# A change to a kernel

A Trainium2 kernel in raw Bass. Each change is traced through the code before it is run; then its result is given, and at the end why.

## The inputs

From the reference program:

~~~python
kernel_name = 'mk_seq_preln_d1_jaxref_r8_8492e7'
~~~

The reference program's inputs, by name, type and shape:

~~~text
L0_attn_x: float32 [2, 1024, 128]
L0_attn_h_filter: float32 [4, 128]
L0_attn_g_filter: float32 [4, 128]
L0_attn_h_synth: float32 [4, 128]
L0_attn_g_synth: float32 [4, 128]
L0_attn_norm_gamma: float32 [128]
L0_attn_norm_beta: float32 [128]
L0_ffn_gate_w: float32 [16, 128]
L0_ffn_up_w: float32 [16, 512, 128]
L0_ffn_up_b: float32 [16, 512]
L0_ffn_gw: float32 [16, 512, 128]
L0_ffn_gb: float32 [16, 512]
L0_ffn_down_w: float32 [16, 128, 512]
L0_ffn_down_b: float32 [16, 128]
L0_ffn_sh_gate_w: float32 [256, 128]
L0_ffn_sh_up_w: float32 [256, 128]
L0_ffn_sh_down_w: float32 [128, 256]
~~~

## The kernel

This version passes the check below. Parts that the changes do not touch are left out, as marked.

~~~python
from contextlib import ExitStack
import concourse.bass as bass
from concourse import mybir
ALU = mybir.AluOpType
ACT = mybir.ActivationFunctionType
AX = mybir.AxisListType
F32 = mybir.dt.float32
F16 = mybir.dt.float16
BF16 = mybir.dt.bfloat16
I32 = mybir.dt.int32
U32 = mybir.dt.uint32
U16 = mybir.dt.uint16
P = 128
# ... lines 14 to 16 left out
def wavelet_attention_moe(nc, x, packed, weights, shared, down_b, out):
    NB, SEQ, C = x.shape
    TOK = NB * SEQ
    E, _, KINDS, FT, _ = weights.shape
    SHT = shared.shape[1] // KINDS
    CAP = -(-TOK * 2 // E)
    BLK = TOK // 256
    BPB = BLK // NB
    NT = TOK // P
# ... lines 26 to 28 left out
    CH = CAP // P
    BITS = 30
    AHEAD = 11
    BETWEEN = (2, 2, 2, 2, 2, 2, 2, 2, 1, 1, 1, 1, 1, 0, 0, 0)
    LOW = 16
    HI = 16
    ROUND16 = 1.5 * 2 ** 27
    h_rows = nc.dram_tensor("h_rows", [TOK, ROW], F32)
    ctx = ExitStack()
    with ctx:
        ctx.enter_context(nc.allow_low_precision(reason="exact integers"))
        def sb(name, shape, dt=F32):
            return ctx.enter_context(nc.sbuf_tensor(name, shape, dt))
        def sem(name):
            return ctx.enter_context(nc.semaphore(name))
        bank = [ctx.enter_context(nc.psum_tensor(f"bank{i}", [P, 512], F32)) for i in range(8)]
        ident = sb("ident", [P, P])
        same8 = sb("same8", [P, P])
# ... lines 47 to 55 stand in the diff
        taps = consts[:, 0:16]
        gate_wT = consts[:, 16:32]
        biasT = consts[:, 32:160].rearrange("p (k j e) -> p k j e", k=2, j=FT)
# ... lines 59 to 67 left out
        gate_cT = sb("gate_cT", [P, E])
        x1T = sb("x1T", [P, 2, 512])
        logits = sb("logits", [P, 256])
        x_tok = sb("x_tok", [P, NT, C])
        x1 = sb("x1", [P, NT, C])
        hrow = sb("hrow", [P, NT, ROW])
        hT = sb("hT", [P, NT, P])
        wT = sb("wT", [P, E, KINDS, FT, P])
        area = sb("area", [P, 2048 + 4 * 514 + 2 * 516 + 2 * 514 * 2 + 4 * 258])
        at = [0]
        def carve(n, base=None):
            if base is not None:
                at[0] = base
            a = area[:, at[0]:at[0] + n]
            at[0] += n
            return a
        xn_tok = carve(2048, 0).rearrange("p (i c) -> p i c", i=NT)
        xp = carve(4 * 514).rearrange("p (r b n) -> p r b n", r=2, b=NB)
        l1p = carve(2 * 516).rearrange("p (b n) -> p b n", b=NB)
        h1p = carve(2 * 514).rearrange("p (b n) -> p b n", b=NB)
# ... lines 88 to 108 stand in the diff
        flat_hT = hT[:, :, :].rearrange("p i t -> p (i t)")
        flat_hrow = hrow[:, :, :].rearrange("p i t -> p (i t)")
        gath = flat_hT[:, 0:GBUF * CH * ROW].rearrange("p (s c r) -> p s c r", s=GBUF, c=CH)
# ... lines 112 to 115 left out
        junk = sb("junk", [P, 3, 256], BF16)
        sgate = sb("sgate", [P, 2, 512])
        SGB = 1024 // CAP
        sgate_e = sgate[:, :, :].rearrange("p t n -> p (t n)").rearrange("p (s n) -> p s n", n=CAP)
# ... lines 120 to 126 stand in the diff
        mean_var = sb("mean_var", [P, NT, 2])
        var_eps = sb("var_eps", [P, NT])
        rstd = sb("rstd", [P, NT])
        sum_var = sb("sum_var", [P, NT])
        shift = sb("shift", [P, NT])
        cnt = sb("cnt", [P, 8], BF16)
        neg_half8 = sb("neg_half8", [P, P], BF16)
        below = sb("below", [P, 256], BF16)
        search = sb("search", [P, 16])
        sh_hid = sb("sh_hid", [P, 2, 2, 512])
        sh_up = sb("sh_up", [P, 2, 512])
# ... lines 138 to 146 stand in the diff
        s_shw = sem("s_shw")
        s_ident = sem("s_ident")
        s_pool = sem("s_pool")
        s_masks = sem("s_masks")
# ... lines 151 to 202 left out
        s_cnt = sem("s_cnt")
        s_cand = sem("s_cand")
        s_cnta = sem("s_cnta")
        s_tot = sem("s_tot")
# ... lines 207 to 212 left out
        s_shout = sem("s_shout")
        s_base = sem("s_base")
# ... lines 215 to 229 stand in the diff
        s_xsT = sem("s_xsT")
        s_xs = sem("s_xs")
# ... lines 232 to 255 left out
        LAST = NT // 4 - 1
        def group(g):
            return slice(4 * g, 4 * g + 4)
        SUMS = [group(0), group(1), group(2), slice(NT - 4, NT - 2), slice(NT - 2, NT)]
        def psum_t(i):
            return bank[i // 4][:, (i % 4) * P:(i % 4 + 1) * P]
        def tiles(b):
            return slice(b * NT // NB, (b + 1) * NT // NB)
        ROUNDS = [b for b in range(BITS - LOW - 2, -1, -2)] + [b for b in range(LOW - 2, -1, -2)]
# ... lines 265 to 270 stand in the diff
        @block.sync
        def _(sp):
# ... lines 273 to 282 left out
            for e in range(E):
# ... lines 284 to 293 left out
            for n in range(NT // 4):
                if n < LAST - 1:
                    sp.wait_ge(s_base, n + 1)
                else:
                    sp.wait_ge(s_lastbase, n - LAST + 2)
# ... lines 299 to 301 left out
            sp.wait_ge(s_store, 16 * (NT // 4))
            sp.wait_ge(s_scat, 16 * CH * E)
        @block.gpsimd
        def _(pool):
            step = [0]
            def link(ins):
                step[0] += 1
                ins.then_inc(s_pool, 1)
                pool.wait_ge(s_pool, step[0])
            link(pool.memset(ident[:, :], 0.0))
            pool.affine_select(out=ident[:, :], in_=ident[:, :], compare_op=ALU.not_equal, fill=1.0, base=0,
                               pattern=[[-1, P]], channel_multiplier=1).then_inc(s_ident, 1)
# ... lines 314 to 323 left out
            link(pool.memset(same8[:, :], 1.0))
            link(pool.affine_select(out=same8[:, :], in_=same8[:, :], compare_op=ALU.is_ge, fill=0.0, base=0,
# ... lines 326 to 343 stand in the diff
                      allow_small_or_imprecise_dtypes=True).then_inc(s_masks, 1)
            def norm_scale(n):
# ... lines 346 to 348 left out
            def sum_scale(n):
                w = SUMS[n]
                pool.wait_ge(s_sq, n + 1)
                link(pool.tensor_scalar(sum_var[:, w], sum_var[:, w], 1.0, LN_EPS, ALU.mult, ALU.add))
# ... lines 353 to 358 stand in the diff
                last = pool.tensor_tensor(x_tok[:, i, :], x_tok[:, i, :], beta_bc, ALU.add)
            last.then_inc(s_beta, 1)
# ... lines 361 to 375 left out
            for n in range(LAST):
                for t in range(SHT):
# ... lines 378 to 381 left out
                    for k in range(0, 512, 64):
                        last = pool.tensor_tensor(sh_hid[:, n % 2, t, k:k + 64], sh_up[:, t, k:k + 64],
                                                  sgate[:, t, k:k + 64], ALU.mult)
# ... lines 385 to 403 stand in the diff
                    pool.wait_ge(s_scat, 16 * CH * e)
# ... lines 405 to 411 stand in the diff
                gather(*divmod(chunk, CH))
            chunk = AHEAD
            for e in range(E):
                scatter(e)
                for _ in range(BETWEEN[e]):
                    gather(*divmod(chunk, CH))
                    chunk += 1
        def weigh(act, e):
            act.wait_ge(s_eb, e + 1)
            for c in range(CH):
# ... lines 422 to 424 left out
        def _(act):
            def diagonals(dst, src, scales):
                for k, scale in enumerate(scales):
                    last = act.activation(dst[:, k, :], src, ACT.Copy, scale=scale)
# ... lines 429 to 438 left out
            def keep_xp(b, r):
                act.wait_ge(s_xnT, 2 * b + r + 1)
                act.copy(xp[:, r, b, 1:N1 + 1], bank[2 * b + r][:, :]).then_inc(s_xp, 1)
# ... lines 442 to 445 left out
            act.copy(gate_cT[:, :], bank[6][:, 0:E]).then_inc(s_gc, 1)
# ... lines 447 to 457 left out
            act.copy(h1p[:, 0, 1:N1 + 1], bank[4][:, :]).then_inc(s_h1a, 1)
# ... lines 459 to 463 left out
            act.copy(vT[:, :, 0:C], bank[6][:, :].rearrange("p (k c) -> p k c", k=4)).then_inc(s_vT, 1)
            act.wait_ge(s_qvT, 2)
            act.copy(kT[:, :], bank[7][:, :]).then_inc(s_kT, 1)
            diagonals(diag_c[:, 0:5, :], centre[:, :], [tap_sum(0, k) for k in range(5)])
            act.wait_ge(s_attnT, 2)
            act.copy(ap_[:, 1, 1:N2 + 1], bank[7][:, 0:N2]).then_inc(s_apa, 1)
            def keep_odd(b):
                act.wait_ge(s_up2, b + 1)
                act.copy(r1p[:, b, 2:N1 + 2:2], ODD_BANK[b][:, 0:N2]).then_inc(s_r1a, 1)
# ... lines 473 to 485 left out
            def keep_x1T(g):
                act.wait_ge(s_x1Tp, g + 1)
                act.copy(x1T[:, g % 2, :], bank[6 + g % 2][:, :]).then_inc(s_x1T, 1)
            def keep_hT(g):
                act.wait_ge(s_hTp, g + 1)
                act.copy(hT[:, group(g), :].rearrange("p i t -> p (i t)"), bank[6 + g % 2][:, :]).then_inc(s_hT, 1)
# ... lines 492 to 505 left out
            def keep_down(n):
# ... lines 507 to 509 left out
                act.copy(sh_down[:, :], bank[4][:, :]).then_inc(s_shdn, 1)
            def count_third(r):
# ... lines 512 to 514 left out
                act.activation(below[:, :], keys_of(r), ACT.Sign, bias=search[:, 4:5], scale=-1.0,
                               accum_out=cnt[:, 2:3]).then_inc(s_cnta, 1)
            def keep_shared(n, part):
                t, kind = divmod(part, 2)
                if kind:
                    act.wait_ge(s_shu, SHT * n + t + 1)
                    act.copy(sh_up[:, t, :], bank[2 + t][:, :]).then_inc(s_shupe, 1)
# ... lines 522 to 526 left out
            def keep_part(r):
                n, part = divmod(r, PERIOD)
# ... lines 529 to 532 left out
            for r in range(len(ROUNDS)):
                count_third(r)
                if r == 0:
                    act.activation(hrow[:, :, C:ROW].rearrange("p (k r) e -> p k r e", r=2),
                                   logits[:, :].rearrange("p (r e k) -> p k r e", r=2, e=E), ACT.Sigmoid).then_inc(s_hrow, 1)
# ... lines 538 to 542 left out
                if r == PERIOD:
                    features((4 * LAST, 4 * LAST + 1))
                if r == PERIOD + 1:
                    features((4 * LAST + 2,))
                if r == PERIOD + 2:
                    features((4 * LAST + 3,)).then_inc(s_hna, 1)
# ... lines 549 to 556 stand in the diff
                e, j = divmod(q, FT)
                act.wait_ge(s_gu, q + 1)
# ... lines 559 to 564 left out
            weigh(act, E - 1)
        @block.vector
        def _(dve):
            step = [0]
            def link(ins):
                step[0] += 1
                ins.then_inc(s_dve, 1)
                dve.wait_ge(s_dve, step[0])
            def row_stats(n, src):
# ... lines 574 to 578 left out
                link(last)
                for i in range(w.start, w.stop):
                    last = dve.bn_aggr(mean_var[:, i, :], stats[:, i, :])
                link(last)
                dve.tensor_scalar(var_eps[:, w], mean_var[:, w, 1], LN_EPS, None, ALU.add).then_inc(s_stats, 1)
            def norm_shift(n):
                w = norm_tiles_of(n)
                dve.wait_ge(s_rstd, n)
                dve.scalar_tensor_tensor(shift[:, w], mean_var[:, w, 0], -1.0, rstd[:, w], ALU.mult, ALU.mult).then_inc(s_shift, 1)
            def norm_tiles(those, dst, src):
                for i in those:
# ... lines 590 to 596 stand in the diff
            dve.wait_ge(s_const, 16)
            syn = taps[:, 8:16].rearrange("p (f k) -> p f k", f=2)
# ... lines 599 to 606 left out
            for b in range(NB):
                dve.wait_ge(s_xp, 2 * b + 2)
                dst = l1p[:, b, 1:N1 + 1]
                for k, (r, o) in enumerate(PHASE):
                    src = xp[:, r, b, o:o + N1]
                    if k == 0:
                        ins = dve.tensor_scalar(dst, src, taps[:, 0:1], None, ALU.mult)
                    else:
                        ins = dve.scalar_tensor_tensor(dst, src, taps[:, k:k + 1], dst, ALU.mult, ALU.add)
# ... lines 616 to 627 left out
            def high1(k):
                r, o = PHASE[k]
                dst, src = h1p[:, 1, 1:N1 + 1], xp[:, r, 1, o:o + N1]
# ... lines 631 to 647 left out
            dve.wait_ge(s_masks, 1)
# ... lines 649 to 652 left out
            dve.tensor_tensor(kvz[:, :, 0:C], kv[:, :, 0:C],
                              same8[:, :].unsqueeze(1).to_broadcast([P, NB, P]), ALU.mult).then_inc(s_kvm, 1)
# ... lines 655 to 661 left out
            for b in range(NB):
                dve.tensor_tensor(attn_tok[:, b, :, :].rearrange("p t (h d) -> p t h d", d=HEAD),
                                  nd[b][:, :, 0:C].rearrange("p t (h d) -> p t h d", d=HEAD),
                                  rden[:, b, :, :].unsqueeze(3).to_broadcast([P, N2 // P, C // HEAD, HEAD]),
                                  ALU.mult).then_inc(s_attn, 1)
# ... lines 667 to 669 left out
            def finish_even(b):
                dve.wait_ge((s_apv, s_apa)[b], 1)
                dst = r1p[:, b, 1:N1 + 1:2]
                for k, o in TAPS[0]:
                    ins = dve.scalar_tensor_tensor(dst, ap_[:, b, o:o + N2], tap_sum(0, k), dst, ALU.mult, ALU.add)
# ... lines 675 to 690 left out
            def block_out(g):
                for n in (g,) if g < LAST else (3, 4):
                    w = SUMS[n]
                    dve.wait_ge(s_sumrstd, n + 1)
                    if g == LAST:
                        dve.wait_ge(s_sq, LAST + 2)
# ... lines 697 to 719 left out
            dve.wait_ge(s_rstd, norm_no("x1", LAST))
            dve.wait_ge(s_logit, 1)
            dve.tensor_tensor(logits[:, :].rearrange("p (r e k) -> p r e k", r=2, e=E),
                              bank[4][:, 0:256].rearrange("p (r e k) -> p r e k", r=2, e=E),
                              rstd[:, :].rearrange("p (k r) -> p r k", r=2).unsqueeze(2).to_broadcast([P, 2, E, BLK]),
                              ALU.mult).then_inc(s_scaled, 1)
            norm_shift(norm_no("x1", LAST))
            low, high = halves[:, 0, :], halves[:, 1, :]
            thr, reached, cand, base, ktab, found = (search[:, a:b] for a, b in ((0, 1), (1, 2), (2, 5), (5, 8), (8, 11),
# ... lines 729 to 740 left out
            for r, bit in enumerate(ROUNDS):
                unit = 1.0 if r < ROUNDS_HIGH else 2.0 ** -LOW
                for k in range(2):
                    last = dve.tensor_scalar(junk[:, k, :], keys, cand[:, k:k + 1], 0.0, ALU.is_ge, ALU.add,
                                             accum_out=cnt[:, k:k + 1])
                last.then_inc(s_cnt, 1)
# ... lines 747 to 753 left out
                dve.wait_ge(s_tot, r + 1)
                link(dve.tensor_scalar(search[:, 11:14], bank[5][:, 509:512], float(CAP), 0.0, ALU.is_ge, ALU.add,
                                       accum_out=reached))
                if bit:
                    dve.scalar_tensor_tensor(cand, reached.to_broadcast([P, 3]), unit * (1 << bit), base, ALU.mult,
# ... lines 759 to 761 left out
                else:
                    owed = None
                    link(raise_thr(unit * (1 << bit)))
                    link(dve.tensor_scalar(found, thr, 0.5 * unit, None, ALU.add))
                    if keys is high:
                        dve.scalar_tensor_tensor(both, high, found, low1, ALU.subtract, ALU.add)
                        dve.memset(thr, 0.5 * 2.0 ** -LOW)
                        for k in range(3):
                            last = dve.memset(cand[:, k:k + 1], float((k + 1) << ROUNDS[r + 1]) * 2.0 ** -LOW + 0.5 * 2.0 ** -LOW)
# ... lines 771 to 846 stand in the diff
                    dve.wait_ge(s_scat, 16 * CH * (e - 1))
                dve.tensor_tensor(eo[:, e % 2, :, :], bank[3 + e % 2][:, 0:CAP].rearrange("p (c d) -> p c d", c=CH),
                                  down_b_bc[:, e, :].unsqueeze(1).to_broadcast([P, CH, C]), ALU.add).then_inc(s_eb, 1)
            dve.wait_ge(s_db_in, 16)
            for q in range(E * FT):
                e, j = divmod(q, FT)
                dve.wait_ge(s_sil, q + 1)
                if e >= 2:
                    dve.wait_ge(s_dn, e - 1)
                dve.scalar_tensor_tensor(hidden[:, e % 2, j, :], up_bank(q)[:, 0:CAP], biasT[:, 0, j, e:e + 1],
# ... lines 857 to 862 stand in the diff
        @block.tensor
        def _(pe):
            pe.wait_ge(s_ident, 1)
            def stay_warm(n, spare):
                for _ in range(n):
                    pe.matmul(spare[:, 0:P], ident[:, :], ident[:, :], start=True, stop=True)
            stay_warm(18, bank[7])
            pe.wait_ge(s_centre, 1)
            pe.wait_ge(s_const, 16)
            pe.matmul(bank[6][:, 0:E], centre[:, :], gate_wT, start=True, stop=True).then_inc(s_gcp, 1)
            stay_warm(8, bank[7])
            def turn_xn(b, r):
                pe.wait_ge((s_xnv, s_xna)[r], b + 1)
                for k in range(BPB):
                    last = pe.transpose(bank[2 * b + r][:, k * P:(k + 1) * P], xn_tok[:, 2 * (b * BPB + k) + r, :],
                                        ident[:, :])
# ... lines 879 to 892 left out
            def place(n, t):
                blk, par = divmod(4 * n + t, 2)
                return blk // BPB, par, (blk % BPB) * P, bank[n][:, t * P:(t + 1) * P]
            def add_xn(n):
                pe.wait_ge(s_xp, 2 * (n // 2) + 2)
                for t in range(4):
                    b, par, m0, dst = place(n, t)
                    pe.matmul(dst, xp[:, par, b, m0 + 1:m0 + 1 + P], ident[:, :], start=(t == 0), stop=False,
                              is_transpose=True, skip_group_check=True)
            def synth(n, those, band, d0):
                for t in those:
                    b, par, m0, dst = place(n, t)
# ... lines 905 to 981 left out
            def features_T(n):
                pe.wait_ge(s_hna, 1)
                if n == 0:
                    pe.wait_ge(s_x1T, LAST + 1)
# ... lines 986 to 1003 left out
            WARM_1 = 10
            WARM_I, WARM_E, WARM_S, WARM_L, WARM_C = 5, 3, 6, 3, 4
# ... lines 1006 to 1018 left out
            pe.wait_ge(s_masks, 1)
            def count(n):
# ... lines 1021 to 1024 left out
                pe.wait_ge(s_cnt, n)
                pe.matmul(bank[5][:, 509:511], same8_bf[:, :], cnt[:, 0:2], start=False, stop=True,
                          skip_group_check=True).then_inc(s_tot, 1)
            def shared_up(n, t, kind):
                if n:
                    pe.wait_ge((s_shsil, s_shupe)[kind], SHT * (n - 1) + t + 1)
                pe.wait_ge(s_hT, n + 1)
                rhs = hT[:, 4 * n:4 * n + 4, :].rearrange("p i t -> p (i t)")
                pe.matmul(bank[2 * kind + t][:, :], sh_wT[:, 2 * kind + t, :], rhs, start=True,
                          stop=True).then_inc((s_shg, s_shu)[kind], 1)
            def shared_down(n, t):
# ... lines 1036 to 1041 left out
                for k in range(SHT):
                    last = pe.matmul(bank[6 if n == LAST else 4][:, t * P:(t + 1) * P], sh_hid[:, n % 2, k, t * P:(t + 1) * P], sh_wT[:, 4 + k, :],
# ... lines 1044 to 1046 left out
            stay_warm(WARM_C, bank[7])
            pe.wait_ge(s_shw, 16)
            pe.wait_ge(s_score, 1)
            for r in range(len(ROUNDS)):
                count(r + 1)
                n, part = divmod(r, PERIOD)
                if n < LAST and part < 4:
                    shared_up(n, part // 2, part % 2)
                    if n:
                        shared_down(n - 1, part)
                if part == 4:
# ... lines 1058 to 1104 stand in the diff
                    pe.wait_ge(s_xs, e)
                if e == 1:
                    pe.wait_ge(s_rows, 2)
                for c in range(CH):
# ... lines 1109 to 1115 stand in the diff
                pe.wait_ge(s_hid, q + 1)
                if j == 0 and e >= 2:
                    pe.wait_ge(s_eb, e - 1)
                for c in range(CH):
                    last = pe.matmul(bank[3 + e % 2][:, c * P:(c + 1) * P], hidden[:, e % 2, j, c * P:(c + 1) * P],
                                     wT[:, e, 2, j, :], start=(j == 0 and c == 0), stop=(j == FT - 1),
                                     skip_group_check=True)
                if j == FT - 1:
                    last.then_inc(s_dn, 1)
            for q in range(E * FT):
                e, j = divmod(q, FT)
# ... lines 1127 to 1135 left out
                          stop=True).then_inc(s_gu, 1)
                if q == FT:
                    down(q - LAG)
# ... lines 1139 to 1144 stand in the diff
                down(q)
_OUTS = [((2, 1024, 128), 'float32')]
def _laid_out(inputs):
# ... lines 1148 to 1151 left out
    E, F, D = ffn("up_w").shape
    ft, sh = F // 128, ffn("sh_up_w").shape[0] // 128
    bias = [b.reshape(E, ft, 128).transpose(2, 1, 0).reshape(128, ft * E) for b in (ffn("up_b"), ffn("gb"))]
    packed = np.concatenate([attn(n).T for n in ("h_filter", "g_filter", "h_synth", "g_synth")]
                            + [ffn("gate_w").T] + bias
                            + [np.broadcast_to(attn(n), (128, D)) for n in ("norm_gamma", "norm_beta")], axis=1)
    rise = [w.reshape(E, ft, 128, D).transpose(0, 3, 1, 2) for w in (ffn("up_w"), ffn("gw"))]
    fall = ffn("down_w").reshape(E, D, ft, 128).transpose(0, 3, 2, 1)
    weights = np.stack(rise + [fall], axis=2)
# ... lines 1161 to 1181 left out
~~~

## The check

Each version is built for the chip and then run in the instruction-level simulator with its race detector on. The run must end, and the outputs must be finite and agree with the reference within bounds. A version can fail by a data race, a semaphore race, a deadlock, NaN or inf, wrong values, a read of memory that it has not written, or a refusal by the build. The simulator fills memory that was never written with NaN and refuses most reads of bytes that still belong to an earlier tile.

## Change 1, to the kernel above

~~~diff
--- before.py
+++ after.py
@@ -47,9 +47,19 @@
         same8_bf = sb("same8_bf", [P, P], BF16)
         earlier = sb("earlier", [P, P], BF16)
         pick = sb("pick", [P, 8])
-        sel_lo = sb("sel_lo", [HI, P])
+        ones = sb("ones", [P, P])
+        until = sb("until", [P, P], BF16)
+        ahead_of = sb("ahead_of", [P, P], BF16)
+        ident_b = sb("ident_b", [P, P], BF16)
+        lift = sb("lift", [P, P], BF16)
+        pick4 = sb("pick4", [P, 4])
+        part16 = sb("part16", [P, 2, 8])
+        part16q = sb("part16q", [P, 2, 8])
+        by_x8 = sb("by_x8", [P, 8])
+        by_x4 = sb("by_x4", [P, 8])
+        place8 = sb("place8", [P, 2, 8])
+        place4 = sb("place4", [P, 2, 4])
         token_no = sb("token_no", [P, 2 * P], F16)
-        ident_h = sb("ident_h", [P, P], F16)
         digit = sb("digit", [P, HI, 8], F16)
         half_pow = sb("half_pow", [P, NT])
         consts = sb("consts", [P, packed.shape[1]])
@@ -88,21 +98,24 @@
         r1p = carve(2 * 514).rearrange("p (b n) -> p b n", b=NB)
         h2p = carve(2 * 258).rearrange("p (b n) -> p b n", b=NB)
         ap_ = carve(2 * 258).rearrange("p (b n) -> p b n", b=NB)
-        one_hi = carve(2048, 0).bitcast(F16).rearrange("p (n a e) -> p n a e", a=HI, e=8)
-        one_lo = carve(2048).bitcast(F16).rearrange("p (n b e) -> p n b e", b=HI, e=8)
-        sel = carve(5 * 256).rearrange("p (k n) -> p k n", k=5)
+        hi_flat = carve(2048, 0).bitcast(F16)
+        lo_flat = carve(2048).bitcast(F16)
+        GROUPS = ((0, 4), (4, 4), (8, 8))
+        def hot(flat, g):
+            e0, n = GROUPS[g]
+            return flat[:, 256 * e0:256 * (e0 + n)].rearrange("p (i a e) -> p i a e", a=HI, e=n)
+        mask_T = carve(5 * 256)[:, 0:256].bitcast(BF16).rearrange("p (k n) -> p k n", k=2)
         carve(3 * 128)
         low1 = carve(256)
         both = carve(256)
         carve(128)
         slot_y = carve(256)
         slot_s = carve(256)
-        carve(256)
+        carve(272)
         slot_h = carve(256).bitcast(F16).rearrange("p (k n) -> p k n", k=2)
         ext = carve(256)
         score2 = carve(256)
         halves = score2[:, :].bitcast(U16).rearrange("p (n h) -> p h n", h=2)
-        slot_f = score2.bitcast(F16).rearrange("p (k n) -> p k n", k=2)
         xselT = carve(2 * CAP, 4104).rearrange("p (s n) -> p s n", s=2)
         hidden = carve(2 * FT * CAP).rearrange("p (s j n) -> p s j n", s=2, j=FT)
         eo = carve(2 * CH * C).rearrange("p (s c d) -> p s c d", s=2, c=CH)
@@ -120,7 +133,8 @@
         UP_BANKS = [bank[i] for i in (0, 1, 2, 6, 7)]
         def up_bank(q):
             return UP_BANKS[q % len(UP_BANKS)]
-        slots = [bank[i][:, 0:256].rearrange("p (r e k) -> p r k e", r=2, k=BLK) for i in (5, 6)]
+        ranks = [v.rearrange("p (r e k) -> p r k e", r=2, k=BLK) for v in (bank[5][:, 0:256], bank[7][:, 256:512])]
+        LIFT = 4096.0
         def by_token(v):
             return v[:, :].rearrange("p (r k e) -> p r k e", r=2, k=BLK)
         stats = sb("stats", [P, NT, 6])
@@ -138,9 +152,8 @@
         sh_down = sb("sh_down", [P, 512])
         diag_c = sh_hid[:, :, :, :].rearrange("p s t n -> p (s t n)")[:, 0:10 * P].rearrange("p (k c) -> p k c", k=10)
         squares = sh_down[:, :].rearrange("p (t c) -> p t c", t=4)
-        itab = sb("itab", [P, 32])
-        itabT = sb("itabT", [HI, 256])
-        rows = sb("rows", [P, 2, CH, 8], U32)
+        itab = sb("itab", [P, HI])
+        rows = sb("rows", [P, CH, E], U32)
         s_x = [sem(f"s_x{h}") for h in range(2 * NB)]
         s_db_in = sem("s_db_in")
         s_wT = [sem(f"s_wT{e}") for e in range(E)]
@@ -215,15 +228,16 @@
         s_store = sem("s_store")
         s_lasthid = sem("s_lasthid")
         s_lastbase = sem("s_lastbase")
-        s_pos = sem("s_pos")
-        s_posT = sem("s_posT")
-        s_slots = sem("s_slots")
+        s_pick = sem("s_pick")
+        s_mask = sem("s_mask")
+        s_maskT = sem("s_maskT")
+        s_gtT = sem("s_gtT")
+        s_eqT = sem("s_eqT")
+        s_rank = sem("s_rank")
         s_beta = sem("s_beta")
         s_hot = sem("s_hot")
         s_tab = sem("s_tab")
-        s_itab = sem("s_itab")
-        s_itT = sem("s_itT")
-        s_itTe = sem("s_itTe")
+        s_spreadL = sem("s_spreadL")
         s_spread = sem("s_spread")
         s_rows = sem("s_rows")
         s_gath = [sem(f"s_gath{i}") for i in range(GBUF)]
@@ -265,6 +279,11 @@
         PERIOD = 5
         ODD_BANK = (bank[5], bank[4])
         ROUNDS_HIGH = (BITS - LOW) // 2
+        def table_of(g):
+            n = HI * GROUPS[g][1]
+            return (bank[6][0:n, 0:n], bank[7][0:n, 0:n], bank[5][0:n, 384:384 + n])[g]
+        def spread_of(g):
+            return bank[5][:, 256 + 16 * g:256 + 16 * g + CH * GROUPS[g][1]]
         def keys_of(r):
             return halves[:, 1, :] if r < ROUNDS_HIGH else both[:, :]
         block = ctx.enter_context(nc.Block())
@@ -326,18 +345,13 @@
                                     pattern=[[-8, 16], [0, 8]], channel_multiplier=1))
             link(pool.affine_select(out=same8[:, :], in_=same8[:, :], compare_op=ALU.is_ge, fill=0.0, base=7,
                                     pattern=[[8, 16], [0, 8]], channel_multiplier=-1))
-            pool.tensor_copy(ident_h[:, :], ident[:, :])
+            pool.tensor_copy(ident_b[:, :], ident[:, :])
             pool.tensor_copy(same8_bf[:, :], same8[:, :])
             pool.tensor_scalar(neg_half8[:, :], same8[:, :], -0.5, 0.0, ALU.mult, ALU.add)
             pool.memset(cnt[:, 4:6], 0.0)
             pool.memset(cnt[:, 6:7], float(P))
             pool.affine_select(out=earlier[:, :], in_=same8[:, :], compare_op=ALU.is_ge, fill=0.0, base=-1,
                                pattern=[[1, P]], channel_multiplier=-1)
-            link(pool.memset(sel_lo[:, :], 1.0))
-            link(pool.affine_select(out=sel_lo[:, :], in_=sel_lo[:, :], compare_op=ALU.is_ge, fill=0.0, base=0,
-                                    pattern=[[1, P]], channel_multiplier=-8))
-            link(pool.affine_select(out=sel_lo[:, :], in_=sel_lo[:, :], compare_op=ALU.is_ge, fill=0.0, base=7,
-                                    pattern=[[-1, P]], channel_multiplier=8))
             pool.iota(digit[:, :, :], pattern=[[-1, HI], [0, 8]], base=-1, channel_multiplier=0,
                       allow_small_or_imprecise_dtypes=True)
             pool.iota(token_no[:, :], pattern=[[1, 2], [256, BLK], [0, E]], base=0, channel_multiplier=2,
@@ -353,6 +367,38 @@
                 pool.tensor_tensor(sum_var[:, w], sum_var[:, w], half_pow[:, w], ALU.pow).then_inc(s_sumrstd, 1)
             norm_scale(norm_no("x", 0))
             norm_scale(norm_no("x", 1))
+            pool.wait_ge(s_pick, 1)
+            pool.memset(part16[:, :, :], 1.0)
+            pool.memset(part16q[:, :, :], 1.0)
+            link(pool.memset(ones[:, :], 1.0))
+            pool.tensor_tensor(pick4[:, :], pick[:, 0:4], pick[:, 4:8], ALU.add)
+            pool.affine_select(out=until[:, :], in_=ones[:, :], compare_op=ALU.is_ge, fill=0.0, base=0,
+                               pattern=[[1, P]], channel_multiplier=-1)
+            pool.affine_select(out=ahead_of[:, :], in_=ones[:, :], compare_op=ALU.is_ge, fill=0.0, base=-1,
+                               pattern=[[1, P]], channel_multiplier=-1)
+            pool.tensor_scalar(lift[:, :], ident[:, :], LIFT, 0.0, ALU.mult, ALU.add)
+            pool.affine_select(out=part16[:, :, :], in_=part16[:, :, :], compare_op=ALU.is_ge, fill=0.0, base=0,
+                               pattern=[[-64, 2], [-8, 8]], channel_multiplier=1)
+            link(pool.affine_select(out=part16q[:, :, :], in_=part16q[:, :, :], compare_op=ALU.is_ge, fill=0.0, base=0,
+                                    pattern=[[-32, 2], [-4, 8]], channel_multiplier=1))
+            pool.affine_select(out=part16[:, :, :], in_=part16[:, :, :], compare_op=ALU.is_ge, fill=0.0, base=7,
+                               pattern=[[64, 2], [8, 8]], channel_multiplier=-1)
+            pool.affine_select(out=part16q[:, :, :], in_=part16q[:, :, :], compare_op=ALU.is_ge, fill=0.0, base=3,
+                               pattern=[[32, 2], [4, 8]], channel_multiplier=-1)
+            for c in range(2):
+                pool.tensor_copy(place8[:, c, :], pick[:, :])
+                last = pool.tensor_copy(place4[:, c, :], pick4[:, :])
+            link(last)
+            pool.tensor_tensor(by_x8[:, :], part16[:, 0, :], part16[:, 1, :], ALU.add)
+            pool.tensor_tensor(by_x4[:, :], part16q[:, 0, :], part16q[:, 1, :], ALU.add)
+            pool.affine_select(out=place8[:, :, :], in_=place8[:, :, :], compare_op=ALU.is_ge, fill=0.0, base=0,
+                               pattern=[[-64, 2], [0, 8]], channel_multiplier=1)
+            link(pool.affine_select(out=place4[:, :, :], in_=place4[:, :, :], compare_op=ALU.is_ge, fill=0.0, base=0,
+                                    pattern=[[-32, 2], [0, 4]], channel_multiplier=1))
+            pool.affine_select(out=place8[:, :, :], in_=place8[:, :, :], compare_op=ALU.is_ge, fill=0.0, base=63,
+                               pattern=[[64, 2], [0, 8]], channel_multiplier=-1)
+            pool.affine_select(out=place4[:, :, :], in_=place4[:, :, :], compare_op=ALU.is_ge, fill=0.0, base=31,
+                               pattern=[[32, 2], [0, 4]], channel_multiplier=-1).then_inc(s_masks, 1)
             pool.wait_ge(s_xna, NB)
             pool.wait_ge(s_r1v, 1)
             for i in range(8, 12):
@@ -385,19 +431,17 @@
                     last.then_inc(s_shhid, 1)
                 if n:
                     shared_add(n - 1)
-            pool.wait_ge(s_itTe, 1)
-            pool.memset(cnt[:, 7:8], 0.0)
             def gather(e, c):
-                g, k = divmod(e, 8)
-                if e % 8 == 0 and c == 0:
-                    pool.wait_ge(s_rows, g + 1)
+                if c == 0:
+                    for g, (e0, _) in enumerate(GROUPS):
+                        if e == e0:
+                            pool.wait_ge(s_rows, g + 1)
                 if e >= GBUF and c == 0:
                     pool.wait_ge(s_eo, CH * (e - GBUF + 1))
                 pool.indirect_dma_start(out=gath[:, e % GBUF, c, :], out_offset=None, in_=h_rows[:, :],
-                                        in_offset=bass.IndirectOffsetOnAxis(ap=rows[:, g, c, k:k + 1], axis=0),
+                                        in_offset=bass.IndirectOffsetOnAxis(ap=rows[:, c, e:e + 1], axis=0),
                                         ).then_inc(s_gath[e % GBUF], 16)
             def scatter(e):
-                g, k = divmod(e, 8)
                 if e == 0:
                     pool.wait_ge(s_store, 16 * (NT // 4))
                 else:
@@ -405,7 +449,7 @@
                 for c in range(CH):
                     pool.wait_ge(s_eo, CH * e + c + 1)
                     pool.indirect_dma_start(out=out_rows, in_=eo[:, e % 2, c, :], in_offset=None,
-                                            out_offset=bass.IndirectOffsetOnAxis(ap=rows[:, g, c, k:k + 1], axis=0),
+                                            out_offset=bass.IndirectOffsetOnAxis(ap=rows[:, c, e:e + 1], axis=0),
                                             compute_op=ALU.add).then_inc(s_scat, 16)
             pool.wait_ge(s_hstore, 16 * NB)
             for chunk in range(AHEAD):
@@ -549,8 +593,8 @@
                 if r in (8, 12):
                     keep_hT(r // 4)
             keep_part(len(ROUNDS) - 1)
-            act.wait_ge(s_posT, 2)
-            act.copy(by_token(slot_s), slots[1]).then_inc(s_slots, 1)
+            act.wait_ge(s_maskT, 1)
+            act.copy(mask_T[:, 0, :], bank[6][:, 0:256]).then_inc(s_gtT, 1)
             for part in (0, 2):
                 keep_shared(LAST, part)
             for q in range(E * FT):
@@ -590,7 +634,7 @@
                     last = dve.tensor_scalar(dst(i), src(i), rstd[:, i:i + 1], shift[:, i:i + 1], ALU.mult, ALU.add)
                 return last
             dve.wait_ge(s_ident, 1)
-            dve.tensor_reduce(pick[:, :], ident[:, :].rearrange("p (a e) -> p e a", e=8), AX.X, ALU.add)
+            dve.tensor_reduce(pick[:, :], ident[:, :].rearrange("p (a e) -> p e a", e=8), AX.X, ALU.add).then_inc(s_pick, 1)
             dve.tensor_scalar(centre[:, :], ident[:, :], -1.0 / C, None, ALU.add).then_inc(s_centre, 1)
             tok = lambda i: x_tok[:, i, :]
             row_stats(1, tok)
@@ -771,76 +815,83 @@
                         last.then_inc(s_cand, 1)
                         dve.wait_ge(s_cand, r + 2)
                         keys = both
-            gt, eq, scan_gt, scan_eq = (sel[:, k, :] for k in range(4))
-            slot_gt, slot_eq = slot_f[:, 0, :], slot_f[:, 1, :]
-            dve.tensor_scalar(gt, both, found, 0.0, ALU.is_gt, ALU.add, accum_out=cnt[:, 0:1])
-            dve.tensor_scalar(eq, both, found, 0.0, ALU.is_equal, ALU.add,
-                              accum_out=cnt[:, 1:2]).then_inc(s_cnt, 1)
-            dve.wait_ge(s_cnt, len(ROUNDS) + 1)
-            dve.tensor_tensor_scan(scan_gt, gt, gt, 0.0, ALU.add, ALU.max)
-            link(dve.tensor_tensor_scan(scan_eq, eq, eq, 0.0, ALU.add, ALU.max))
-            dve.wait_ge(s_tot, len(ROUNDS) + 1)
-            dve.scalar_tensor_tensor(slot_gt, scan_gt, bank[5][:, 510:511], gt, ALU.add, ALU.mult)
-            dve.scalar_tensor_tensor(slot_eq, scan_eq, bank[5][:, 511:512], eq, ALU.add, ALU.mult).then_inc(s_pos, 1)
-            dve.wait_ge(s_posT, 1)
-            link(dve.tensor_scalar(by_token(slot_y), slots[0], -(HI + 1) / 2, ROUND16, ALU.add, ALU.add))
-            dve.wait_ge(s_slots, 1)
+            dve.tensor_scalar(junk[:, 0, :], both, found, 0.0, ALU.is_gt, ALU.add,
+                              accum_out=cnt[:, 0:1]).then_inc(s_mask, 1)
+            dve.tensor_scalar(junk[:, 1, :], both, found, 0.0, ALU.is_equal, ALU.add,
+                              accum_out=cnt[:, 1:2]).then_inc(s_mask, 1)
+            dve.wait_ge(s_maskT, 2)
+            dve.tensor_copy(mask_T[:, 1, :], bank[7][:, 0:256]).then_inc(s_eqT, 1)
+            dve.wait_ge(s_masks, 2)
+            dve.wait_ge(s_rank, 1)
+            link(dve.tensor_tensor(by_token(slot_s), ranks[0], ranks[1], ALU.max))
+            link(dve.tensor_scalar(slot_y[:, :], slot_s[:, :], -(HI + 1) / 2, ROUND16, ALU.add, ALU.add))
             link(dve.scalar_tensor_tensor(slot_h[:, 1, :], slot_y[:, :], ROUND16, slot_s[:, :], ALU.subtract,
                                           ALU.subtract))
-            def one_hot(dst, k, g):
-                part = slot_h[:, k, :].rearrange("p (n e) -> p n e", e=8)[:, g::2, :]
-                return dve.tensor_tensor(dst[:, g::2, :, :], part.unsqueeze(2).to_broadcast([P, NT, HI, 8]),
-                                         digit[:, :, :].unsqueeze(1).to_broadcast([P, NT, HI, 8]), ALU.is_equal)
-            def times_token(g):
-                lo = one_lo[:, g::2, :, :]
-                tok_g = token_no[:, :].rearrange("p (n e) -> p n e", e=8)[:, g::2, :]
-                return dve.tensor_tensor(lo, lo, tok_g.unsqueeze(2).to_broadcast([P, NT, HI, 8]), ALU.mult)
-            def own_expert(g):
+            def slot_part(k, g, i0, i1):
+                e0, n = GROUPS[g]
+                part = slot_h[:, k, :].rearrange("p (i e) -> p i e", e=E)[:, i0:i1, e0:e0 + n]
+                return (part.unsqueeze(2).to_broadcast([P, i1 - i0, HI, n]),
+                        digit[:, :, 0:n].unsqueeze(1).to_broadcast([P, i1 - i0, HI, n]))
+            def hot_lo(g, i0, i1):
+                part, digits = slot_part(1, g, i0, i1)
+                return dve.tensor_tensor(hot(lo_flat, g)[:, i0:i1, :, :], part, digits, ALU.is_equal)
+            def times_token(g, i0, i1):
+                e0, n = GROUPS[g]
+                lo = hot(lo_flat, g)[:, i0:i1, :, :]
+                tok_g = token_no[:, :].rearrange("p (i e) -> p i e", e=E)[:, i0:i1, e0:e0 + n]
+                return dve.tensor_tensor(lo, lo, tok_g.unsqueeze(2).to_broadcast([P, i1 - i0, HI, n]), ALU.mult)
+            def hot_hi(g, i0, i1):
+                part, digits = slot_part(0, g, i0, i1)
+                return dve.tensor_tensor(hot(hi_flat, g)[:, i0:i1, :, :], part, digits,
+                                         ALU.is_equal).then_inc(s_hot, 1)
+            def lay_table(g):
+                n = GROUPS[g][1]
+                m = HI * n
+                own, by_x = ((pick4, by_x4), (pick4, by_x4), (pick, by_x8))[g]
                 dve.wait_ge(s_tab, g + 1)
-                link(dve.tensor_tensor(ext[:, 0:P].rearrange("p (b e) -> p b e", e=8),
-                                       bank[6 + g][:, 0:P].rearrange("p (b e) -> p b e", e=8),
-                                       pick[:, :].unsqueeze(1).to_broadcast([P, HI, 8]), ALU.mult))
-                dve.tensor_reduce(itab[:, g * HI:(g + 1) * HI], ext[:, 0:P].rearrange("p (b e) -> p b e", e=8), AX.X,
-                                  ALU.add).then_inc(s_itab, 1)
-            def keep_table(g):
-                dve.wait_ge(s_itT, g + 1)
-                dve.tensor_copy(itabT[:, g * P:(g + 1) * P], bank[5][0:HI, 0:P]).then_inc(s_itTe, 1)
+                link(dve.tensor_tensor(ext[0:m, 0:m].rearrange("p (b e) -> p b e", e=n),
+                                       table_of(g).rearrange("p (b e) -> p b e", e=n),
+                                       own[0:m, 0:n].unsqueeze(1).to_broadcast([m, HI, n]), ALU.mult))
+                link(dve.tensor_reduce(itab[0:m, :], ext[0:m, 0:m].rearrange("p (b e) -> p b e", e=n), AX.X, ALU.add))
+                dve.tensor_tensor(ext[0:m, P:2 * P].rearrange("p (b x) -> p b x", x=8),
+                                  itab[0:m, :].unsqueeze(2).to_broadcast([m, HI, 8]),
+                                  by_x[0:m, :].unsqueeze(1).to_broadcast([m, HI, 8]), ALU.mult).then_inc(s_spreadL, 1)
             def slot_rows(g):
+                e0, n = GROUPS[g]
                 dve.wait_ge(s_spread, g + 1)
-                link(dve.tensor_tensor(ext[:, P:2 * P].rearrange("p (g e a) -> p g e a", g=CH, e=8),
-                                       bank[5][:, P:2 * P].rearrange("p (g a e) -> p g e a", g=CH, e=8),
-                                       pick[:, :].unsqueeze(1).unsqueeze(1).to_broadcast([P, CH, 8, 8]), ALU.mult))
-                dve.tensor_reduce(rows[:, g, :, :].rearrange("p c e -> p (c e)"),
-                                  ext[:, P:2 * P].rearrange("p (m a) -> p m a", a=8), AX.X, ALU.add).then_inc(s_rows, 1)
+                dve.tensor_copy(rows[:, :, e0:e0 + n],
+                                spread_of(g).rearrange("p (c e) -> p c e", c=CH)).then_inc(s_rows, 1)
             def add_shared(n, src):
                 x1_n = x1[:, group(n), :].rearrange("p i c -> p (i c)")
                 dve.wait_ge(s_shout, n + 1)
                 dve.tensor_tensor(x1_n, src[:, :], x1_n, ALU.add).then_inc(s_lastbase, 1)
-            dve.tensor_scalar(slot_h[:, 0, :], slot_y[:, :], HI - ROUND16, -1.0 / HI, ALU.add, ALU.mult)
-            link(one_hot(one_lo, 1, 0))
-            times_token(0)
-            one_hot(one_hi, 0, 0).then_inc(s_hot, 1)
-            link(one_hot(one_lo, 1, 1))
-            own_expert(0)
-            keep_table(0)
+            link(hot_lo(0, 0, NT))
+            times_token(0, 0, NT)
+            link(dve.tensor_scalar(slot_h[:, 0, :], slot_y[:, :], HI - LIFT - ROUND16, -1.0 / HI, ALU.add, ALU.mult))
+            for half in range(2):
+                hot_hi(0, half * NT // 2, (half + 1) * NT // 2)
+            link(hot_lo(1, 0, NT))
+            lay_table(0)
             slot_rows(0)
+            times_token(1, 0, NT)
+            for half in range(2):
+                hot_hi(1, half * NT // 2, (half + 1) * NT // 2)
             for t in range(SHT):
                 dve.wait_ge(s_shsil, SHT * LAST + t + 1)
                 dve.wait_ge(s_shu, SHT * LAST + t + 1)
                 dve.tensor_tensor(sh_hid[:, LAST % 2, t, :], bank[2 + t][:, :], sgate[:, t, :], ALU.mult).then_inc(s_lasthid, 1)
             add_shared(LAST - 1, bank[4])
-            times_token(1)
-            one_hot(one_hi, 0, 1).then_inc(s_hot, 1)
+            lay_table(1)
+            slot_rows(1)
             add_shared(LAST, bank[6])
             def keep_x(e):
                 dve.wait_ge(s_xsT, e + 1)
                 if e >= 2:
                     dve.wait_ge(s_gu, FT * (e - 1))
                 dve.tensor_copy(xselT[:, e % 2, :], bank[5 if e else 3][:, 0:CAP]).then_inc(s_xs, 1)
-            own_expert(1)
-            keep_table(1)
             keep_x(0)
-            slot_rows(1)
+            LATER = {3: (hot_lo, 0), 4: (hot_lo, 1), 5: (times_token, 0), 6: (times_token, 1),
+                     7: (hot_hi, 0), 8: (hot_hi, 1)}
             def add_bias(e):
                 dve.wait_ge(s_dn, e + 1)
                 if e >= 2:
@@ -857,6 +908,15 @@
                                          sgate_e[:, q % SGB, :], ALU.add, ALU.mult).then_inc(s_hid, 1)
                 if (q == FT or j == 1 and e > 1):
                     add_bias(e - 1)
+                if q in LATER:
+                    piece, half = LATER[q]
+                    last = piece(2, half * NT // 2, (half + 1) * NT // 2)
+                    if piece is hot_lo:
+                        link(last)
+                if q == 10:
+                    lay_table(2)
+                if q == 11:
+                    slot_rows(2)
                 if j == 2 and e + 1 < E:
                     keep_x(e + 1)
             add_bias(E - 1)
@@ -1058,47 +1118,58 @@
                     stay_warm(WARM_S, bank[6 + n % 2])
                 if r in (1, 7, 11):
                     features_T(1 + r // 4)
-            pe.wait_ge(s_cnt, len(ROUNDS) + 1)
-            pe.matmul(bank[5][:, 510:511], earlier[:, :], cnt[:, 0:1], start=True, stop=True)
-            pe.matmul(bank[5][:, 511:512], same8_bf[:, :], cnt[:, 0:1], start=True, stop=False)
-            pe.matmul(bank[5][:, 511:512], earlier[:, :], cnt[:, 1:2], start=False, stop=True).then_inc(s_tot, 1)
+            for k in range(2):
+                pe.wait_ge(s_mask, k + 1)
+                for r in range(2):
+                    last = pe.matmul(bank[6 + k][:, r * P:(r + 1) * P], junk[:, k, r:256:2], ident_b[:, :],
+                                     start=True, stop=True)
+                last.then_inc(s_maskT, 1)
+            pe.wait_ge(s_masks, 2)
+            rank = (bank[5][:, 0:256], bank[7][:, 256:512])
+            both_r = lambda m: m[:, :].unsqueeze(1).to_broadcast([P, 2, P])
+            for k, col, weights_of in ((0, 0, earlier), (1, 0, same8_bf), (1, 1, earlier)):
+                pe.matmul(rank[k], cnt[:, col:col + 1].to_broadcast([P, P]), both_r(weights_of),
+                          start=(col == 0), stop=False, skip_group_check=True)
+            for k in range(2):
+                pe.wait_ge((s_gtT, s_eqT)[k], 1)
+                pe.matmul(rank[k], lift[:, :], mask_T[:, k, :], start=False, stop=False, skip_group_check=True)
+                pe.matmul(rank[k], until[:, :], mask_T[:, k, 0:P].unsqueeze(1).to_broadcast([P, 2, P]), start=False,
+                          stop=False, skip_group_check=True)
+                pe.matmul(rank[k][:, 0:P], ahead_of[:, :], mask_T[:, k, P:2 * P], start=False, stop=False,
+                          skip_group_check=True)
+                last = pe.matmul(rank[k][:, P:2 * P], until[:, :], mask_T[:, k, P:2 * P], start=False, stop=True,
+                                 skip_group_check=True)
+            last.then_inc(s_rank, 1)
             for t in range(4):
                 shared_down(LAST - 1, t)
-            pe.wait_ge(s_pos, 1)
-            for i in (5, 6):
-                for r in range(2):
-                    for k in range(2):
-                        last = pe.matmul(bank[i][:, r * P:(r + 1) * P], slot_f[:, k, r:256:2], ident_h[:, :],
-                                         start=(k == 0), stop=(k == 1))
-                last.then_inc(s_posT, 1)
-            for t in range(4):
-                shared_up(LAST, t // 2, t % 2)
-            stay_warm(WARM_I, bank[7])
+            shared_up(LAST, 0, 0)
+            spare = bank[5][:, 384:512]
+            stay_warm(WARM_I, spare)
             def table(g):
-                pe.wait_ge(s_hot, g + 1)
+                m = HI * GROUPS[g][1]
                 for i in range(NT):
-                    n = 2 * i + g
-                    last = pe.matmul(bank[6 + g][:, 0:P], one_hi[:, n, :, :].rearrange("p a e -> p (a e)"),
-                                     one_lo[:, n, :, :].rearrange("p b e -> p (b e)"), start=(i == 0), stop=(i == NT - 1))
+                    if i % (NT // 2) == 0:
+                        pe.wait_ge(s_hot, 2 * g + 2 * i // NT + 1)
+                    last = pe.matmul(table_of(g), hot(hi_flat, g)[:, i, :, :].rearrange("p a e -> p (a e)"),
+                                     hot(lo_flat, g)[:, i, :, :].rearrange("p b e -> p (b e)"), start=(i == 0), stop=(i == NT - 1))
                 last.then_inc(s_tab, 1)
-            def turn_table(g):
-                pe.wait_ge(s_itab, g + 1)
-                pe.transpose(bank[5][0:HI, 0:P], itab[:, g * HI:(g + 1) * HI], ident[:, :]).then_inc(s_itT, 1)
             def spread(g):
-                pe.wait_ge(s_itTe, g + 1)
-                pe.matmul(bank[5][:, P:2 * P], sel_lo[:, :], itabT[:, g * P:(g + 1) * P], start=True,
+                m = HI * GROUPS[g][1]
+                pe.wait_ge(s_spreadL, g + 1)
+                place = (place4, place4, place8)[g]
+                pe.matmul(spread_of(g), ext[0:m, P:2 * P], place[0:m, :, :].rearrange("p c e -> p (c e)"), start=True,
                           stop=True).then_inc(s_spread, 1)
             table(0)
-            turn_table(0)
+            shared_up(LAST, 0, 1)
             spread(0)
+            shared_up(LAST, 1, 0)
+            shared_up(LAST, 1, 1)
+            table(1)
             pe.wait_ge(s_shsil, SHT * (LAST + 1))
-            stay_warm(WARM_1, bank[1])
             for t in range(4):
                 shared_down(LAST, t)
-            stay_warm(WARM_E, bank[1])
-            table(1)
-            pe.wait_ge(s_rows, 1)
-            turn_table(1)
+            spread(1)
+            stay_warm(WARM_E, spare)
             def turn_x(e):
                 pe.wait_ge(s_gath[e % GBUF], 16 * CH * (e // GBUF + 1))
                 if e:
@@ -1109,7 +1180,6 @@
                     last = pe.transpose(bank[5 if e else 3][:, c * P:(c + 1) * P], gath[:, e % GBUF, c, 0:C], ident[:, :])
                 last.then_inc(s_xsT, 1)
             turn_x(0)
-            spread(1)
             LAG = 2
             def down(q):
                 e, j = divmod(q, FT)
@@ -1139,6 +1209,10 @@
                     down(q - 1)
                 elif q >= LAG and q != FT + 1:
                     down(q - LAG)
+                if q == 9:
+                    table(2)
+                if q == 10:
+                    spread(2)
                 if j == 2 and e + 1 < E:
                     turn_x(e + 1)
             for q in range(E * FT - LAG, E * FT):
~~~

### Trace

1. Hunks in order, no judgement.
- Buffers: `sel_lo`, `ident_h` go. `ones`, `until`, `ahead_of`, `ident_b`, `lift`, `pick4`, `part16`, `part16q`, `by_x8`, `by_x4`, `place8`, `place4` come.
- Area: `hi_flat`, `lo_flat`, `hot`, `mask_T` replace the one-hots and `sel`. `carve(256)` becomes `carve(272)`. `slot_f` goes.
- `ranks` sits on bank 5 columns 0:256 and bank 7 columns 256:512. `LIFT` is 4096.
- `itab` shrinks and `rows` becomes `[P, CH, E]`.
- Semaphores: `s_pick`, `s_mask`, `s_maskT`, `s_gtT`, `s_eqT`, `s_rank`, `s_spreadL` come. `s_pos`, `s_posT`, `s_slots`, `s_itab`, `s_itT`, `s_itTe` go.
- `table_of` uses banks 6, 7 and 5. `spread_of` uses bank 5 from column 256.
- Pool: constants are built after `s_pick`, with a second `s_masks` increment. `gather` waits by group.
- ACT copies bank 6 into `mask_T[:, 0]`. `pick`'s reduce gains `s_pick`.
- DVE: masks, the bank 7 copy, `max` of ranks, decode, tables, and `LATER` pieces in the q loop.
- PE: mask transposes, rank sums, tables, `spare` warm-ups on bank 5, `table(2)` and `spread(2)` in the q loop.

2. Sizes. `consts[:, 32:160]` has 128 = 2·FT·E columns, so with E = 16 FT is 4. NT = 16, CAP = 256, CH = 2. The area holds 2048+2056+1032+2056+1032 = 8224 words. Carves run: `hi_flat` 0:2048, `lo_flat` 2048:4096, `mask_T` 4096:4352 of a 1280 block, `low1` 5760, `both` 6016:6272, `slot_y` 6400, `slot_s` 6656:6912, pad to 7184, `slot_h` 7184:7440, `ext` 7440:7696, `score2` 7696:7952. All fit.

3. Does late `slot_h` survive the expert loop? `xselT` is 4104:4616, `hidden` 4616:6664, `eo` 6664:7176. `slot_h` begins at 7184, so `hot_lo` and `hot_hi` at q = 3..8 read intact digits. `xselT` covers `mask_T`, but DVE reaches `keep_x(0)` after `dve.wait_ge(s_rank, 1)`, when the PE reads of `mask_T` are finished.

4. Rank arithmetic. `same8` has blocks of 8 partitions. The stationary `junk[:, k, r:256:2]` gives `[n', p]` = mask at column 2n'+r. `until` is inclusive (q ≥ p) and `ahead_of` strict. Position 2m' gets r=0 up to m' and r=1 before m'; position 2m'+1 gets both up to m'. That matches the old scan. Counts up to 256 are exact in BF16. Members get +4096; non-members stay far below it.

5. Decode. `ROUND16` = 1.5·2^27 has spacing 16. For slot 4096+1, minus 8.5 rounds to 4096; part 1 is 4096−4097 = −1, which is digit 0. Part 0 is −(4096+16−4096)/16 = −1, again digit 0. For 4096+256 both are −16. For 4096+257 part 0 is −17, which matches none. `HI - LIFT - ROUND16` is a multiple of 16 and exact in fp32. The arithmetic closes, given correct operands.

6. Operand check for the max: `dve.tensor_tensor(by_token(slot_s), ranks[0], ranks[1], ALU.max)`. Both inputs are PSUM tensors, bank 5 and bank 7. The Trainium skill's PSUM page states that a VectorE instruction may take one tensor input from PSUM, and that a second one reads as zeros without an error. Neither input is a pointer scalar, so no exception applies. On the chip every threshold-equal token would lose its rank. Whether the builder refuses this, or the simulator reproduces the zeros, is not shown. This is a fault, with its first symptom open.

7. Masks hand-off. DVE increments `s_mask` to 1 and 2. PE waits 1, transposes gt into bank 6, waits 2, transposes eq into bank 7 columns 0:256, and `s_maskT` reaches 2. ACT waits 1 and copies bank 6. DVE waits 2 and runs `dve.tensor_copy(mask_T[:, 1, :], bank[7][:, 0:256]).then_inc(s_eqT, 1)`.

8. What does PE do meanwhile? It runs `pe.wait_ge(s_masks, 2)`, a Pool count concerning constants only. Then the first loop: k=0, col 0 writes bank 5 with start; k=1, col 0 writes `rank[1]` = bank 7 columns 256:512 with start; k=1, col 1 adds there. The wait `pe.wait_ge((s_gtT, s_eqT)[k], 1)` stands only in the following loop. Thus two PE writes to bank 7 have no order against the DVE read of bank 7, in the same four quadrants.

9. Do disjoint columns close it? No. The skill's PSUM page says that a TensorE write and a VectorE read in one bank and quadrant collide even at different columns, with an error notification and wrong read data. The matmul can start right after the eq transposes, one rank-0 matmul later, just when `s_maskT` releases DVE. The `start=True` itself clears only bits, not the data in 0:256, so the collision is the issue.

10. Same pattern elsewhere. After `s_rank`, DVE reads bank 5 0:256. PE runs `shared_down`, `shared_up`, then `stay_warm(WARM_I, spare)` on bank 5 384:512, with no printed wait on that DVE read. After `spread(1)`, DVE's `slot_rows(1)` reads bank 5 near column 272 while `stay_warm(WARM_E, spare)` writes bank 5 at once. Neither is ordered by a wait that covers the read.

11. `table(2)` at PE q=9: `down(7)` has waited `s_hid` ≥ 8, which lies after DVE's `keep_x(2)` at q=6 and `slot_rows(1)`. The bank 5 reads are over. `spread(2)` waits `s_spreadL` 3, after `lay_table(2)`.
`slot_rows(2)` at DVE q=11 needs `s_spread` 3, and PE supplies it at q=10 without needing DVE's q=11. No deadlock there.

12. `s_hot` counts: `table(g)` waits 2g+1 at i=0 and 2g+2 at i=8. For g=2 these are 5 and 6, given by `hot_hi` at q=7 and q=8. This closes.

13. Removed waits: `pool.wait_ge(s_itTe, 1)` only paced a memset; gathers still wait `s_rows` 1, 2, 3 at experts 0, 4, 8. With `AHEAD` = 11, the prologue covers experts up to 5, below 8, so Pool does not stall on group 2 there. Expert 8's first chunk is 16; `BETWEEN` brings 2 per expert, so it is requested after `scatter(2)`, whose hidden q up to 11 can finish. This closes as well.

14. `pick` is read by Pool after `s_pick`, and `place8`/`place4` reach PE through `s_masks` 2. The halves of `part16` are written and linked before their sums. The final unlinked selects follow the `link` on the first `place4` select, which also covers the `place8` select before it.

15. Weighing. Two faults stand. The double PSUM operand of step 6 comes later in execution, and would come first only if the builder checks it. The bank 7 overlap of steps 8 and 9 is unordered on the page, comes first in the run, and recurs on bank 5. The forecast is a race report on a PSUM bank; the next likeliest is a refusal over the two PSUM inputs.

Verdict before the run: it fails with a data race (chance of passing: 22 in 100).

### Result

The version was refused by the build.

~~~text
AssertionError: tensor_tensor: in0 and in1 cannot both be in PSUM; an instruction reads at most one non-scalar input from PSUM (copy one to SBUF first)
  line 1253, in kernel: wavelet_attention_moe(nc, *args)
  line 610, in wavelet_attention_moe: @block.vector
  line 826, in _: link(dve.tensor_tensor(by_token(slot_s), ranks[0], ranks[1], ALU.max))
~~~

## Trying a fix

Step 6 found this: line 826 is its `ALU.max`, whose in0 and in1 are `ranks[0]` and `ranks[1]`, banks 5 and 7. One must pass through SBUF. Steps 8 to 10 name bank overlaps the refusal leaves untested; those also need ordering or another bank.

~~~diff
--- before.py
+++ after.py
@@ -824,5 +824,6 @@
             dve.wait_ge(s_masks, 2)
             dve.wait_ge(s_rank, 1)
-            link(dve.tensor_tensor(by_token(slot_s), ranks[0], ranks[1], ALU.max))
+            link(dve.tensor_copy(by_token(slot_s), ranks[0]))
+            link(dve.tensor_tensor(by_token(slot_s), ranks[1], by_token(slot_s), ALU.max))
             link(dve.tensor_scalar(slot_y[:, :], slot_s[:, :], -(HI + 1) / 2, ROUND16, ALU.add, ALU.add))
             link(dve.scalar_tensor_tensor(slot_h[:, 1, :], slot_y[:, :], ROUND16, slot_s[:, :], ALU.subtract,
@@ -1126,4 +1127,5 @@
                 last.then_inc(s_maskT, 1)
             pe.wait_ge(s_masks, 2)
+            pe.wait_ge(s_eqT, 1)
             rank = (bank[5][:, 0:256], bank[7][:, 256:512])
             both_r = lambda m: m[:, :].unsqueeze(1).to_broadcast([P, 2, P])
@@ -1144,6 +1146,5 @@
                 shared_down(LAST - 1, t)
             shared_up(LAST, 0, 0)
-            spare = bank[5][:, 384:512]
-            stay_warm(WARM_I, spare)
+            stay_warm(WARM_I, bank[6])
             def table(g):
                 m = HI * GROUPS[g][1]
@@ -1170,5 +1171,5 @@
                 shared_down(LAST, t)
             spread(1)
-            stay_warm(WARM_E, spare)
+            stay_warm(WARM_E, bank[7])
             def turn_x(e):
                 pe.wait_ge(s_gath[e % GBUF], 16 * CH * (e // GBUF + 1))
~~~

The copy and the linked max each read one PSUM tensor. The `s_eqT` wait needs no later PE work, so it adds no cycle. Bank 6 is free for `WARM_I` once `s_gtT` has been waited on, and bank 7 for `WARM_E` once `spread(1)` has waited on `s_spreadL`. The remaining risk is a build or ordering fault the refusal hid, perhaps in broadcast matmul operands or left-out waits. A pass is more likely than not. Chance of passing: 72 in 100.

The patched version passed the check.

The run confirms that the build accepts the copy followed by the max, and that the whole passes the check; it was not run on a chip. The patch cures the fault. The `s_eqT` wait and the moves to banks 6 and 7 were not tested alone. That wait gives up the overlap of the rank-base matmuls with DVE's copy of bank 7. No other printed instruction shows two PSUM tensor inputs.

## Why change 1 failed

The deciding rule is the operand limit on the Trainium skill's PSUM page: a VectorE instruction may take at most one tensor input from PSUM. A rearranged view stays in PSUM. Before the change, ACT copied `slots[1]` to `slot_s` in SBUF, and DVE read `slots[0]` alone in a `tensor_scalar`. The build refuses this version, so no program exists and nothing reaches a chip.

The trace in hindsight. Step 6 found the fault and its rule, but left open "Whether the builder refuses this". Step 15 then ranked it behind the bank 7 overlap because it "comes later in execution", and its forecast of a race report was wrong. The operand spaces are fixed by the printed `ranks` line and certain on every schedule, and a builder check comes before any simulated race.

The overlaps of steps 8 to 10 were never run, since the first version was refused and the patched version removes them: the rank matmuls follow the `s_eqT` wait, and the warm-ups go to banks 6 and 7. The runs therefore do not show whether the check would have reported them.

To carry over. When a change feeds matmul results straight into a two-tensor VectorE instruction, trace both inputs back through their views to their memory. Two PSUM tensors break an operand rule, and a builder that asserts on it stops before any race can be met.
